# Placement of the Scalar engine's PSUM evacuation of the transposed first-layer output within the pipelined batch loop

A Trainium2 kernel in raw Bass, reviewed for correctness before it was run.

## The reference

~~~python
import numpy as np
import jax
import jax.numpy as jnp
def _softmax(x, axis=-1):
    return jax.nn.softmax(x, axis=axis)
def _gelu(x):
    return jax.nn.gelu(x, approximate=True)
def _silu(x):
    return jax.nn.silu(x)
def _sigmoid(x):
    return jax.nn.sigmoid(x)
def _layernorm(x, axis=-1, eps=1e-05):
    m = jnp.mean(x, axis=axis, keepdims=True)
    v = jnp.var(x, axis=axis, keepdims=True)
    return (x - m) / jnp.sqrt(v + eps)
def _scatter_add(tgt, idx, src, axis=0):
    return tgt.at[idx].add(src)
def _segment_sum(src, seg, n):
    return jax.ops.segment_sum(src, seg, n)
kernel_name = 'mk_adj_resnorm_d2_adj_r2_676e5a'
def setup_inputs(seed: int=0):
    np.random.seed(seed)
    _w = jnp.asarray
    def _rec_inputs():
        import jax
        import jax.numpy as jnp
        _gk = jax.random.key(seed)
        x = -0.0002928 + 1 * jax.random.normal(jax.random.fold_in(_gk, 1), (16, 512, 256), jnp.float32)
        _a = jax.random.bernoulli(jax.random.fold_in(_gk, 2), 0.015625, (512, 512))
        _a = jnp.logical_or(_a, jnp.swapaxes(_a, -1, -2))
        _a = jnp.logical_or(_a, jnp.eye(512, dtype=bool))
        adj = _a.astype(jnp.int32)
        return (x, adj)
    x, adj = _rec_inputs()
    def _L0_gnn_setup():
        import jax, jax.numpy as jnp
        import numpy as np
        D_MODEL = 256
        NUM_HEADS = 8
        D_HEAD = D_MODEL // NUM_HEADS
        B, N = (4, 1024)
        key = jax.random.key(seed)
        ks = jax.random.split(key, 10)
        s = 1.0 / np.sqrt(D_MODEL)
        inp = {'h': jax.random.normal(ks[0], (B, N, D_MODEL), dtype=jnp.float32), 'adj': jax.random.randint(ks[1], (N, N), 0, 2, dtype=jnp.int32), 'Wq': jax.random.uniform(ks[2], (D_MODEL, D_MODEL), jnp.float32, -s, s), 'bq': jax.random.uniform(ks[3], (D_MODEL,), jnp.float32, -s, s), 'Wk': jax.random.uniform(ks[4], (D_MODEL, D_MODEL), jnp.float32, -s, s), 'bk': jax.random.uniform(ks[5], (D_MODEL,), jnp.float32, -s, s), 'Wv': jax.random.uniform(ks[6], (D_MODEL, D_MODEL), jnp.float32, -s, s), 'bv': jax.random.uniform(ks[7], (D_MODEL,), jnp.float32, -s, s), 'Wo': jax.random.uniform(ks[8], (D_MODEL, D_MODEL), jnp.float32, -s, s), 'bo': jax.random.uniform(ks[9], (D_MODEL,), jnp.float32, -s, s)}
        return inp
    _L0_gnn_all = _L0_gnn_setup()
    _L0_gnn_in = {k: v for k, v in _L0_gnn_all.items() if k in ('Wq', 'bq', 'Wk', 'bk', 'Wv', 'bv', 'Wo', 'bo')}
    del _L0_gnn_all
    def _L1_gnn_setup():
        import jax, jax.numpy as jnp
        import numpy as np
        B, N, F, F1 = (512, 75, 256, 128)
        NEG = -1000000000.0
        ALPHA = 0.2
        key = jax.random.key(seed)
        k1, k2, k3, k4 = jax.random.split(key, 4)
        X = jax.random.normal(k1, (B, N, F), dtype=jnp.float32)
        A = jax.random.randint(k2, (N, N), 0, 2, dtype=jnp.int32)
        W = jax.random.normal(k3, (F, F1), dtype=jnp.float32) * (1.0 / np.sqrt(F))
        a = jax.random.normal(k4, (2, F1, 1), dtype=jnp.float32) * (1.0 / np.sqrt(F1))
        return {'X': X, 'A': A, 'W': W, 'a': a}
    _L1_gnn_all = _L1_gnn_setup()
    _L1_gnn_in = {k: v for k, v in _L1_gnn_all.items() if k in ('W', 'a')}
    del _L1_gnn_all
    return {'x': x, 'adj': adj, 'L0_gnn_Wq': _L0_gnn_in['Wq'], 'L0_gnn_bq': _L0_gnn_in['bq'], 'L0_gnn_Wk': _L0_gnn_in['Wk'], 'L0_gnn_bk': _L0_gnn_in['bk'], 'L0_gnn_Wv': _L0_gnn_in['Wv'], 'L0_gnn_bv': _L0_gnn_in['bv'], 'L0_gnn_Wo': _L0_gnn_in['Wo'], 'L0_gnn_bo': _L0_gnn_in['bo'], 'L1_gnn_W': _L1_gnn_in['W'], 'L1_gnn_a': _L1_gnn_in['a']}
def reference(x, adj, L0_gnn_Wq, L0_gnn_bq, L0_gnn_Wk, L0_gnn_bk, L0_gnn_Wv, L0_gnn_bv, L0_gnn_Wo, L0_gnn_bo, L1_gnn_W, L1_gnn_a):
    import jax
    import jax.numpy as jnp
    def _L0_gnn_ref(h, adj, Wq, bq, Wk, bk, Wv, bv, Wo, bo):
        import jax, jax.numpy as jnp
        import numpy as np
        D_MODEL = 256
        NUM_HEADS = 8
        D_HEAD = D_MODEL // NUM_HEADS
        B, N = (4, 1024)
        b, n, _ = h.shape
        def split_heads(x):
            return x.reshape(b, n, NUM_HEADS, D_HEAD).transpose(0, 2, 1, 3)
        q = split_heads(h @ Wq.T + bq)
        k = split_heads(h @ Wk.T + bk)
        v = split_heads(h @ Wv.T + bv)
        scale = 1.0 / np.sqrt(D_HEAD)
        scores = jnp.einsum('bhqd,bhkd->bhqk', q, k) * scale
        mask = (adj == 0)[None, None, :, :]
        scores = jnp.where(mask, -jnp.inf, scores)
        attn = jax.nn.softmax(scores, axis=-1)
        out = jnp.einsum('bhqk,bhkd->bhqd', attn, v)
        out = out.transpose(0, 2, 1, 3).reshape(b, n, D_MODEL)
        return out @ Wo.T + bo
    def _L1_gnn_ref(X, A, W, a):
        import jax, jax.numpy as jnp
        import numpy as np
        B, N, F, F1 = (512, 75, 256, 128)
        NEG = -1000000000.0
        ALPHA = 0.2
        h = jnp.einsum('bnf,fo->bno', X, W)
        att_self = jnp.einsum('bno,od->bnd', h, a[0])
        att_neigh = jnp.einsum('bno,od->bnd', h, a[1])
        e = att_self + jnp.swapaxes(att_neigh, 1, 2)
        e = jax.nn.leaky_relu(e, ALPHA)
        adj = A.astype(h.dtype)
        e = e + NEG * (1.0 - adj)[None, :, :]
        alpha = jax.nn.softmax(e, axis=-1)
        out = jnp.einsum('bij,bjo->bio', alpha, h)
        return jnp.concatenate([out, h], axis=-1)
    x = _layernorm(x + _L0_gnn_ref(x, adj, L0_gnn_Wq, L0_gnn_bq, L0_gnn_Wk, L0_gnn_bk, L0_gnn_Wv, L0_gnn_bv, L0_gnn_Wo, L0_gnn_bo), axis=-1)
    x = _layernorm(x + _L1_gnn_ref(x, adj, L1_gnn_W, L1_gnn_a), axis=-1)
    return x
_drawn_inputs = setup_inputs
def setup_inputs(seed=0):
    import zlib
    import numpy as np
    out = dict(_drawn_inputs(seed))
    spreads = {}
    factors = {'L0_gnn_bq': 32.228, 'L0_gnn_bk': 64.0}
    for name, (base, spread) in spreads.items():
        noise = np.random.default_rng([zlib.crc32(name.encode()), seed]).standard_normal(out[name].shape)
        drawn = base * np.exp(spread * noise) if base else spread * noise
        out[name] = jnp.asarray(drawn.astype(out[name].dtype))
    for name, factor in factors.items():
        out[name] = (out[name] * factor).astype(out[name].dtype)
    return out
~~~

## The kernel before

This version passed the check below.

Parts that the change does not touch are left out, as marked.

~~~python
from contextlib import ExitStack
import concourse.bass as bass
from concourse import mybir
F32 = mybir.dt.float32
F32R = mybir.dt.float32r
I32 = mybir.dt.int32
ALU = mybir.AluOpType
ACT = mybir.ActivationFunctionType
P = 128
EPS = 1e-5
ALPHA = 0.2
NEG = -1e9
HUGE = 1e30
TOP = 3e38
def gat_kernel(nc, x, adj, Wq, bq, Wk, bk, Wv, bv, Wo, bo, W1, a1, out):
    B, N, D = x.shape
    H = 8
    DH = D // H
    SCALE = float(DH) ** -0.5
    T = N // P
    C = D // P
    O1 = W1.shape[1]
    HALF = N // 2
    U = 2 * H
    G = P // DH
    RING = 4
    SCORE_LEAD = 4
    LEAD = 3
    EXP_LEAD = 2
    NORM_LEAD = 1
# ... lines 31 to 33 left out
    with ExitStack() as ctx:
        def sb(name, shape, dt=F32):
            return ctx.enter_context(nc.sbuf_tensor(name, shape, dt))
        def pb(name, shape):
            return ctx.enter_context(nc.psum_tensor(name, shape, F32))
        def sem(name):
            return ctx.enter_context(nc.semaphore(name))
# ... lines 41 to 69 left out
        rden = sb("rden", [P, RING, 2])
        pt_hi = sb("pt_hi", [P, 2, T, HALF], F32R)
        pt_lo = sb("pt_lo", [P, 2, T, HALF], F32R)
        ot_hi = sb("ot_hi", [P, T, N], F32R)
        ot_lo = sb("ot_lo", [P, T, N], F32R)
# ... lines 75 to 80 left out
        x1 = sb("x1", [P, T, D])
        x1t = sb("x1t", [P, C, N])
        h = sb("h", [P, T, O1 + 1])
        edge = sb("edge", [P, T, N])
# ... lines 85 to 92 left out
        wo_rows = p1t[:, 0:2, :]
        a_rows = x1t[:, 0, 0:2 * O1].rearrange("p (a o) -> p a o", a=2)
        a_prod = x1t[:, 1, 0:O1]
        w1_a = row_min[:, 0:2, :]
        adj_in = probs[:, 0:2, :, :].bitcast(I32).rearrange("p r s n -> p (r s) n")
        s_bank = pb("s_bank", [P, 2, N])
        pt_bank = pb("pt_bank", [P, 2, T, P])
        o_bank = pb("o_bank", [P, N])
        m0, m1, m2 = (pb(f"m{i}", [P, N]) for i in range(3))
        h_bank = m0[:, 0:3 * (O1 + 1)].rearrange("p (t o) -> p t o", t=3)
        wo_turned = pt_bank[:, :, :, :].rearrange("p s k q -> p (s k q)").rearrange("p (g o) -> p g o", g=T)
# ... lines 104 to 143 left out
        x1_done = sem("x1_done")
        x1t_done = sem("x1t_done")
        x1t_copied = sem("x1t_copied")
        h_done = sem("h_done")
        h_copied = sem("h_copied")
# ... lines 149 to 181 left out
        def _(sp):
            for m, w in enumerate((Wq, Wk, Wv)):
                sp.dma_start(w_in[:, m], w.rearrange("(c p) i -> p c i", p=P)).then_inc(s_const, 16)
            sp.dma_start(x_in[:, :, :], x_view[0]).then_inc(x_loaded, 16)
            wo_cols = wo_rows.rearrange("p c (g k d) -> p c g k d", k=2, d=DH)
            for copy in range(2):
                for c in range(C):
                    sp.dma_start(wo_cols[:, c, :, copy, :],
                                 Wo[c * P:(c + 1) * P, :].rearrange("p (g d) -> p g d", d=DH)
                                 ).then_inc(s_wo_rows, 16)
# ... lines 192 to 199 left out
            def stack(a, heads_of):
# ... lines 201 to 205 left out
                for dst, srcs in ((q_stack, (q_hi, q_hi, q_lo)), (k_stack, (k_hi, k_lo, k_hi))):
                    for r, src in enumerate(srcs):
                        sp.dma_start(dst[DH * r:DH * (r + 1), g:H:G, :].bitcast(F32), src[rows, :, :].bitcast(F32)
                                     ).then_inc(stacked[g], 16)
# ... lines 210 to 228 left out
        def _(pe):
            pe.wait_ge(ident_done, 1)
            pe.wait_ge(s_const, 16 * 9)
            for m, bank in enumerate((m0, m1, m2)):
                for c in range(C):
                    for o in range(C):
# ... lines 235 to 280 left out
            def pv(g, u, b):
# ... lines 282 to 287 left out
                for kt in range(T):
                    for part in (pt_hi, pt_lo):
                        mm = nc.tensor.matmul(o_bank[:, 0:HALF], v_cols[:, kt, head, :], part[:, u % 2, kt, :],
                                              start=(head % 2 == 0 and kt == 0 and part is pt_hi),
                                              stop=(head % 2 == 1 and kt == T - 1 and part is pt_lo))
                mm.then_inc(pv_done, 1)
            def out_projection(half, i):
                rows = slice((2 * half + i) * P, (2 * half + i + 1) * P)
                for pair in range(T):
                    mm = three_products(m0[:, i * D:(i + 1) * D], ot_hi[:, pair, rows], ot_lo[:, pair, rows],
                                        wo_hi[:, pair, :], wo_lo[:, pair, :], pair == 0, pair == T - 1)
                if i == 1:
                    mm.then_inc(wo_done, 1)
            def x1_transposed(half, bank):
                for c in range(C):
                    for i in range(2):
                        mm = nc.tensor.transpose(bank[:, (c * 2 + i) * P:(c * 2 + i + 1) * P],
                                                 x1[:, 2 * half + i, c * P:(c + 1) * P], ident[:, :])
                mm.then_inc(x1t_done, 1)
            def p1_transposed(t, bank):
                for kt in range(T):
                    mm = nc.tensor.transpose(bank[:, kt * P:(kt + 1) * P], edge[:, t, kt * P:(kt + 1) * P], ident[:, :])
                mm.then_inc(p1_turned, 1)
            def pv1(half, bank):
                for i in range(2):
                    for kt in range(T):
                        mm = nc.tensor.matmul(bank[:, i * P:(i + 1) * P], p1t[:, 2 * half + i, kt * P:(kt + 1) * P],
                                              h[:, kt, 0:O1], start=(kt == 0), stop=(kt == T - 1))
                mm.then_inc(pv1_done, 1)
            pe.wait_ge(x_loaded, 16)
            x_transposed(0, 0, m0)
            x_transposed(0, 1, m1)
            pe.wait_ge(xt_hi_done, 2)
            pe.wait_ge(xt_lo_done, 2)
            qk_tile(0, 0, m0)
            qk_tile(1, 0, m1)
            qk_tile(0, 1, m2)
            pe.wait_ge(qk_lo_done, 1)
            qk_tile(1, 1, m0)
            pe.wait_ge(qk_lo_done, 4)
            v_half(0, m0)
            pe.wait_ge(v_new_done, 1)
            v_half(1, m0)
            for g in range(SCORE_LEAD):
                for s in range(2):
                    scores(g, g, 0, s)
            def iteration(b, has_next, has_main, has_prev, has_late):
                a, c = b + 1, b - 1
                for u in range(U):
                    g = U * b + u
                    if has_main:
                        probs_transposed(g, u, 0)
                    if (has_main and u > 0) or (has_prev and u == 0):
                        pv(g - 1, (u - 1) % U, b if u > 0 else c)
                    if has_main:
                        probs_transposed(g, u, 1)
                    for s in range(2):
                        if has_main and (u + SCORE_LEAD < U or has_next):
                            scores(g + SCORE_LEAD, (u + SCORE_LEAD) % U, b if u + SCORE_LEAD < U else a, s)
                    if has_late and u == 0:
                        pv1(1, m2)
                    if has_prev:
                        if u == 1:
                            wait(pe, ot_lo_done, 8 * c + 8)
                            wait(pe, y_done, 2 * c + 1)
                            out_projection(1, 0)
                            out_projection(1, 1)
                        if u == 4:
                            wait(pe, x1_done, 4 * c + 2)
                            wait(pe, z_left_done, 4 * c)
                            x1_transposed(0, m1)
                            wait(pe, x1_done, 4 * c + 4)
                            x1_transposed(1, m2)
                        if u == 5:
                            wait(pe, x1t_copied, 2 * c + 2)
                            wait(pe, y_done, 2 * c + 2)
                            for t in range(T):
                                dst = m0[:, t * (O1 + 1):(t + 1) * (O1 + 1)] if t < 3 else m1[:, 0:O1 + 1]
                                for k in range(C):
                                    mm = nc.tensor.matmul(dst, x1t[:, k, t * P:(t + 1) * P], w1[:, k, :],
                                                          start=(k == 0), stop=(k == C - 1))
                            mm.then_inc(h_done, 1)
                        if u == 6:
                            for k in range(C):
                                mm = nc.tensor.matmul(m2[:, :], w1_neigh[:, k, :], x1t[:, k, :],
                                                      start=(k == 0), stop=(k == C - 1))
                            mm.then_inc(neigh_done, 1)
                    if has_next:
                        if u == 6:
                            wait(pe, x_loaded, 16 * (a + 1))
                            wait(pe, v_new_done, 2 * a)
                            if has_prev:
                                wait(pe, h_copied, 2 * c + 2)
                            x_transposed(a, 0, m0)
                            x_transposed(a, 1, m1)
                        if u == 7:
                            wait(pe, xt_lo_done, 2 * a + 2)
                            qk_tile(0, 0, m0)
                        if u == 8:
                            qk_tile(1, 0, m1)
                        if u == 9:
                            if has_prev:
                                wait(pe, edges_done, 4 * c + 4)
                            qk_tile(0, 1, m2)
                            wait(pe, qk_lo_done, 4 * a + 1)
                            qk_tile(1, 1, m0)
                        if u == 10:
                            wait(pe, qk_lo_done, 4 * a + 2)
                            v_half(0, m1)
                        if u == 11:
                            wait(pe, qk_lo_done, 4 * a + 4)
                            v_half(1, m0)
                    if has_prev:
                        if u == 12:
                            wait(pe, p1_done, 4 * c + 2)
                            wait(pe, edges_done, 4 * c + 4)
                            if has_next:
                                wait(pe, v_new_done, 2 * a + 1)
                            p1_transposed(0, m1)
                            p1_transposed(1, m2)
                        if u == 13:
                            wait(pe, p1_done, 4 * c + 4)
                            wait(pe, p1t_copied, 4 * c + 2)
                            p1_transposed(2, m1)
                            p1_transposed(3, m2)
                    if has_main:
                        if u == 13:
                            wait(pe, ot_lo_done, 8 * b + 4)
                            if has_next:
                                wait(pe, v_new_done, 2 * a + 2)
                            out_projection(0, 0)
                        if u == 14:
                            out_projection(0, 1)
                    if has_prev and u == 15:
                        wait(pe, p1t_copied, 4 * c + 4)
                        pv1(0, m1)
                if not has_main:
                    pv1(1, m2)
            batches(pe, iteration)
        @block.scalar
        def _(act):
            act.wait_ge(w_turned, 4)
            for m, bank in enumerate((m0, m1, m2)):
                nc.scalar.activation(qkv_hi[:, m, :, :].rearrange("p c d -> p (c d)"), bank[:, :], ACT.Copy,
                                     scale=(-SCALE if m == 0 else 1.0)).then_inc(w_hi_done, 1)
            nc.scalar.copy(wo_hi[:, :, :], wo_turned).then_inc(w_hi_done, 1)
            def x_hi(a, c, bank):
                wait(act, xt_done, 2 * a + c + 1)
                wait(act, v_done, 2 * a)
                nc.scalar.copy(xt_hi[:, c, :], bank[:, :]).then_inc(xt_hi_done, 1)
            def qk_hi(a, n, dst, tile, bias, bank):
                wait(act, qk_done, 4 * a + n + 1)
                if n == 0:
                    for g in range(G):
                        wait(act, stacked[g], 6 * 16 * a)
                nc.scalar.activation(dst[:, tile, :], bank[:, :], ACT.Identity, bias=bias[:, tile:tile + 1]
                                     ).then_inc(qk_hi_done, 1)
            def exponential(g, u, s):
                wait(act, masked, 2 * g + s + 1)
                p = probs[:, u % RING, s, :]
                nc.scalar.activation(p, p, ACT.Exp, bias=row_min[:, u % RING, s:s + 1], scale=-1.0,
                                     accum_out=den[:, u % RING, s:s + 1]).then_inc(exp_done, 1)
            def pt_high(g, u, s):
                wait(act, turned, 2 * g + s + 1)
                if s == 0:
                    wait(act, pv_done, g - 1)
                nc.scalar.copy(pt_hi[:, u % 2, :, s * P:(s + 1) * P], pt_bank[:, s, :, :]).then_inc(pt_hi_done, 1)
            def ot_high(b, pair_of_batch):
                half, pair = divmod(pair_of_batch, T)
                wait(act, pv_done, U * b + 2 * pair_of_batch + 2)
                if pair == 0:
                    wait(act, wo_done, 2 * (b - 1) + half + 1)
                nc.scalar.copy(ot_hi[:, pair, half * HALF:(half + 1) * HALF], o_bank[:, 0:HALF]
                               ).then_inc(ot_hi_done, 1)
            act.wait_ge(consts_done, 1)
            x_hi(0, 0, m0)
            x_hi(0, 1, m1)
            qk_hi(0, 0, q_hi, 0, bias_q, m0)
            qk_hi(0, 1, k_hi, 0, bias_k, m1)
            qk_hi(0, 2, q_hi, 1, bias_q, m2)
            qk_hi(0, 3, k_hi, 1, bias_k, m0)
            for g in range(EXP_LEAD):
                for s in range(2):
                    exponential(g, g, s)
            def iteration(b, has_next, has_main, has_prev, has_late):
                a, c = b + 1, b - 1
                for u in range(U):
                    g = U * b + u
                    if has_main:
                        pt_high(g, u, 0)
                    if has_main and u % 2 == 0 and u > 0:
                        ot_high(b, u // 2 - 1)
                    if has_prev and u == 0:
                        ot_high(c, H - 1)
                    if has_main:
                        pt_high(g, u, 1)
                    for s in range(2):
                        if has_main and (u + EXP_LEAD < U or has_next):
                            exponential(g + EXP_LEAD, (u + EXP_LEAD) % U, s)
                    if has_prev:
                        if u in (3, 4):
                            half, bank = ((0, m1), (1, m2))[u - 3]
                            wait(act, x1t_done, 2 * c + half + 1)
                            nc.scalar.copy(x1t[:, :, half * HALF:(half + 1) * HALF],
                                           bank[:, :].rearrange("p (c n) -> p c n", c=C)).then_inc(x1t_copied, 1)
                        if u == 5:
                            wait(act, h_done, c + 1)
                            wait(act, z_right_done, c)
                            wait(act, pv1_done, 2 * c)
                            nc.scalar.copy(h[:, 0:3, :], h_bank).then_inc(h_copied, 1)
                            nc.scalar.copy(h[:, 3, :], m1[:, 0:O1 + 1]).then_inc(h_copied, 1)
                        if u in (7, 8):
                            for t in (0, 1) if u == 7 else (2, 3):
                                wait(act, neigh_done, c + 1)
                                wait(act, h_copied, 2 * c + 2)
                                nc.scalar.activation(edge[:, t, :], m2[:, :], ACT.Identity,
                                                     bias=h[:, t, O1:O1 + 1], scale=-1.0).then_inc(edges_done, 1)
                        for t in {11: (0, 1), 12: (2, 3)}.get(u, ()):
                            wait(act, edges_masked, 4 * c + t + 1)
                            nc.scalar.activation(edge[:, t, :], edge[:, t, :], ACT.Exp, bias=edge_min[:, t:t + 1],
                                                 scale=-1.0, accum_out=den1[:, t:t + 1]).then_inc(p1_done, 1)
                    if has_next:
                        if u == 6:
                            x_hi(a, 0, m0)
                            x_hi(a, 1, m1)
                        if u == 7:
                            qk_hi(a, 0, q_hi, 0, bias_q, m0)
                        if u == 8:
                            qk_hi(a, 1, k_hi, 0, bias_k, m1)
                        if u == 9:
                            qk_hi(a, 2, q_hi, 1, bias_q, m2)
                            qk_hi(a, 3, k_hi, 1, bias_k, m0)
                    if has_prev and u in (12, 13):
                        for t, bank in (((0, m1), (1, m2)), ((2, m1), (3, m2)))[u - 12]:
                            wait(act, p1_turned, 4 * c + t + 1)
                            wait(act, pv1_done, 2 * c)
                            nc.scalar.copy(p1t[:, t, :], bank[:, :]).then_inc(p1t_copied, 1)
            batches(act, iteration)
        @block.vector
        def _(dve):
            dve.wait_ge(s_adj, 16)
            nc.vector.tensor_scalar(mask0[:, :, :], adj_in, 0, HUGE, ALU.is_equal, ALU.mult)
            nc.vector.tensor_scalar(mask1[:, :, :], adj_in, NEG, -NEG, ALU.mult, ALU.add).then_inc(consts_done, 1)
            dve.wait_ge(s_const, 16 * 9)
            nc.vector.memset(neg_half[:, :], -0.5).then_inc(consts_done, 1)
            nc.vector.tensor_scalar(bias_q[:, :], bias_q[:, :], -SCALE, None, ALU.mult).then_inc(consts_done, 1)
            for m, bank in enumerate((m0, m1, m2)):
                dve.wait_ge(w_hi_done, m + 1)
                nc.vector.scalar_tensor_tensor(qkv_lo[:, m, :, :].rearrange("p c d -> p (c d)"), bank[:, :],
                                               (-SCALE if m == 0 else 1.0),
                                               qkv_hi[:, m, :, :].bitcast(F32).rearrange("p c d -> p (c d)"),
                                               ALU.mult, ALU.subtract).then_inc(w_lo_done, 1)
            dve.wait_ge(w_hi_done, 4)
            nc.vector.tensor_tensor(wo_lo[:, :, :], wo_turned, wo_hi[:, :, :].bitcast(F32), ALU.subtract
                                    ).then_inc(w_lo_done, 1)
            nc.vector.memset(w1_neigh[:, :, :], 0.0).then_inc(w1_steps, 1)
            for part in range(2):
                for k in range(C):
                    nc.vector.tensor_tensor_reduce(a_prod, w1[:, k, 0:O1], a_rows[:, part, :], 1.0, 0.0, ALU.mult, ALU.add,
                                                   w1_a[:, part, k:k + 1]).then_inc(w1_steps, 1)
                    dve.wait_ge(w1_steps, 2 * part + k + 2)
            for k in range(C):
                nc.vector.tensor_scalar(w1[:, k, O1:O1 + 1], w1_a[:, 0, k:k + 1], -1.0, None, ALU.mult)
                nc.vector.tensor_scalar(w1_neigh[:, k, :], w1_neigh[:, k, :], w1_a[:, 1, k:k + 1], None, ALU.add
                                        ).then_inc(w1_steps, 1)
            dve.wait_ge(w1_steps, 7)
            def x_low(a, c, bank):
                wait(dve, xt_hi_done, 2 * a + c + 1)
                nc.vector.tensor_tensor(xt_lo[:, c, :], bank[:, :], xt_hi[:, c, :].bitcast(F32), ALU.subtract
                                        ).then_inc(xt_lo_done, 1)
            def qk_low(a, n, lo, hi, tile, bias, bank):
                wait(dve, qk_hi_done, 4 * a + n + 1)
                nc.vector.scalar_tensor_tensor(lo[:, tile, :], bank[:, :], bias[:, tile:tile + 1],
                                               hi[:, tile, :].bitcast(F32), ALU.add, ALU.subtract
                                               ).then_inc(qk_lo_done, 1)
            def v_add(a, half, bank):
                wait(dve, v_done, 2 * a + half + 1)
                wait(dve, v_cols_done, 4 * a)
                nc.vector.tensor_tensor(v_new[:, 2 * half:2 * half + 2, :],
                                        bank[:, :].rearrange("p (t d) -> p t d", t=2),
                                        bias_v[:, None, :].broadcast_to([P, 2, D]), ALU.add).then_inc(v_new_done, 1)
            def mask(g, u, s):
                wait(dve, turned, 2 * (g - RING) + s + 1)
                wait_apart(dve, dve_passed, scores_done, 2 * g + s + 1)
                nc.vector.tensor_tensor_reduce(probs[:, u % RING, s, :], s_bank[:, s, :],
                                               mask0[:, 2 * (u // H) + s, :], 1.0, TOP, ALU.add, ALU.min,
                                               row_min[:, u % RING, s:s + 1]).then_inc(masked, 1)
            def reciprocal(g, u):
                wait(dve, exp_done, 2 * g + 2)
                nc.vector.reciprocal(rden[:, u % RING, :], den[:, u % RING, :]).then_inc(rden_done, 1)
            def pt_low(g, u, s):
                wait(dve, pt_hi_done, 2 * g + s + 1)
                cols = slice(s * P, (s + 1) * P)
                nc.vector.tensor_tensor(pt_lo[:, u % 2, :, cols], pt_bank[:, s, :, :],
                                        pt_hi[:, u % 2, :, cols].bitcast(F32), ALU.subtract).then_inc(pt_lo_done, 1)
            def ot_low(b, pair_of_batch):
                half, pair = divmod(pair_of_batch, T)
                wait(dve, ot_hi_done, 8 * b + pair_of_batch + 1)
                cols = slice(half * HALF, (half + 1) * HALF)
                nc.vector.tensor_tensor(ot_lo[:, pair, cols], o_bank[:, 0:HALF], ot_hi[:, pair, cols].bitcast(F32),
                                        ALU.subtract).then_inc(ot_lo_done, 1)
            def residual(b, half):
                wait(dve, wo_done, 2 * b + half + 1)
                wait(dve, x_bo_done, 2 * b + half + 1)
                wait(dve, x1_done, 4 * (b - 1) + 2 * half + 2)
                rows = slice(2 * half, 2 * half + 2)
                nc.vector.tensor_tensor(y[:, rows, :], m0[:, :].rearrange("p (t d) -> p t d", t=2),
                                        x_bo[:, rows, :], ALU.add).then_inc(y_done, 1)
            def row_moments(b, half):
                wait(dve, y_done, 2 * b + half + 1)
                for t in (2 * half, 2 * half + 1):
                    nc.vector.bn_stats(stats[:, t, :], y[:, t, :]).then_inc(stats_done, 1)
                for t in (2 * half, 2 * half + 1):
                    wait_apart(dve, dve_passed, stats_done, 4 * b + t + 1)
                    nc.vector.bn_aggr(moments[:, t, :], stats[:, t, :]).then_inc(moments_done, 1)
            def leaky(c, t):
                wait(dve, edges_done, 4 * c + t + 1)
                nc.vector.scalar_tensor_tensor(edge[:, t, :], edge[:, t, :], ALPHA, edge[:, t, :],
                                               ALU.mult, ALU.min).then_inc(leaky_done, 1)
            def edge_mask(c, t):
                wait_apart(dve, dve_passed, leaky_done, 4 * c + t + 1)
                nc.vector.tensor_tensor_reduce(edge[:, t, :], edge[:, t, :], mask1[:, t, :], 1.0, TOP,
                                               ALU.add, ALU.min, edge_min[:, t:t + 1]).then_inc(edges_masked, 1)
            def left_output(c, half, bank):
                wait(dve, pv1_done, 2 * c + half + 1)
                wait(dve, rden1_done, c + 1)
                wait(dve, z_right_done, c + 1)
                tiles = (2 * half, 2 * half + 1)
                for t in tiles:
                    nc.vector.scalar_tensor_tensor(z[:, t, 0:O1], bank[:, (t % 2) * P:(t % 2 + 1) * P],
                                                   rden1[:, t:t + 1], x1[:, t, 0:O1], ALU.mult, ALU.add
                                                   ).then_inc(z_left_done, 1)
                for t in tiles:
                    wait(dve, z_left_done, 4 * c + t + 1)
                    nc.vector.bn_stats(stats2[:, t, :], z[:, t, :]).then_inc(stats2_done, 1)
                for t in tiles:
                    wait_apart(dve, dve_passed, stats2_done, 4 * c + t + 1)
                    nc.vector.bn_aggr(moments2[:, t, :], stats2[:, t, :]).then_inc(moments2_done, 1)
            x_low(0, 0, m0)
            x_low(0, 1, m1)
            qk_low(0, 0, q_lo, q_hi, 0, bias_q, m0)
            qk_low(0, 1, k_lo, k_hi, 0, bias_k, m1)
            qk_low(0, 2, q_lo, q_hi, 1, bias_q, m2)
            qk_low(0, 3, k_lo, k_hi, 1, bias_k, m0)
            v_add(0, 0, m0)
            v_add(0, 1, m0)
            for g in range(LEAD):
                for s in range(2):
                    mask(g, g, s)
            for g in range(NORM_LEAD):
                reciprocal(g, g)
            def iteration(b, has_next, has_main, has_prev, has_late):
                a, c = b + 1, b - 1
                for u in range(U):
                    g = U * b + u
                    if has_main and (u + LEAD < U or has_next):
                        mask(g + LEAD, (u + LEAD) % U, 0)
                    if has_main and (u + NORM_LEAD < U or has_next):
                        reciprocal(g + NORM_LEAD, (u + NORM_LEAD) % U)
                    if has_main and (u + LEAD < U or has_next):
                        mask(g + LEAD, (u + LEAD) % U, 1)
                    if has_late and u in (0, 1):
                        left_output(c - 1, u, (m1, m2)[u])
                    if has_prev:
                        if u == 2:
                            residual(c, 1)
                            row_moments(c, 1)
                        if u in (8, 9):
                            leaky(c, 2 * (u - 8))
                            leaky(c, 2 * (u - 8) + 1)
                        if u in (11, 12):
                            edge_mask(c, 2 * (u - 11))
                            edge_mask(c, 2 * (u - 11) + 1)
                        if u == 14:
                            wait(dve, p1_done, 4 * c + 4)
                            nc.vector.reciprocal(rden1[:, :], den1[:, :]).then_inc(rden1_done, 1)
                    if has_next:
                        if u == 7:
                            x_low(a, 0, m0)
                            x_low(a, 1, m1)
                        if u == 8:
                            qk_low(a, 0, q_lo, q_hi, 0, bias_q, m0)
                        if u == 9:
                            qk_low(a, 1, k_lo, k_hi, 0, bias_k, m1)
                        if u == 10:
                            qk_low(a, 2, q_lo, q_hi, 1, bias_q, m2)
                            qk_low(a, 3, k_lo, k_hi, 1, bias_k, m0)
                        if u == 11:
                            v_add(a, 0, m1)
                        if u == 12:
                            v_add(a, 1, m0)
                    if has_main and u == 15:
                        residual(b, 0)
                        row_moments(b, 0)
                    if has_main:
                        pt_low(g, u, 0)
                    if has_main and u % 2 == 0 and u > 0:
                        ot_low(b, u // 2 - 1)
                    if has_prev and u == 0:
                        ot_low(c, H - 1)
                    if has_main:
                        pt_low(g, u, 1)
                if not has_main:
                    left_output(c, 0, m1)
                    left_output(c, 1, m2)
            batches(dve, iteration)
        @block.gpsimd
# ... lines 695 to 799 left out
_INS = ['x', 'adj', 'L0_gnn_Wq', 'L0_gnn_bq', 'L0_gnn_Wk', 'L0_gnn_bk', 'L0_gnn_Wv', 'L0_gnn_bv', 'L0_gnn_Wo',
        'L0_gnn_bo', 'L1_gnn_W', 'L1_gnn_a']
_OUTS = [((16, 512, 256), 'float32')]
def kernel(**inputs):
# ... lines 804 to 809 left out
    for name in _INS:
        a = _np.ascontiguousarray(inputs[name])
        arrays[f"in_{name}_dram"] = a
        args.append(nc.dram_tensor(f"in_{name}_dram", a.shape, _mybir.dt.from_np(a.dtype), kind="ExternalInput").ap())
    for i, (shape, dtype) in enumerate(_OUTS):
        dt = _mybir.dt.from_np(_np.dtype(dtype))
        args.append(nc.dram_tensor(f"out_{i}_dram", shape, dt, kind="ExternalOutput").ap())
# ... lines 817 to 820 left out
~~~

## The change

The Scalar engine copies the two halves of the transposed layer-one result out of banks `m1` and `m2` into `x1t`, which feeds the second layer's projections. Tensor issues both transposes at step `u == 4`, so the change has Scalar do both copies at its own step 4, after that step's probability copies and exponentials. Scalar then no longer sits at the end of step 3 waiting for work that Tensor does a step later. Order, counts and data of the two copies stay the same.

~~~diff
--- before.py
+++ after.py
@@ -484,13 +484,13 @@
                     for s in range(2):
                         if has_main and (u + EXP_LEAD < U or has_next):
                             exponential(g + EXP_LEAD, (u + EXP_LEAD) % U, s)
                     if has_prev:
-                        if u in (3, 4):
-                            half, bank = ((0, m1), (1, m2))[u - 3]
-                            wait(act, x1t_done, 2 * c + half + 1)
-                            nc.scalar.copy(x1t[:, :, half * HALF:(half + 1) * HALF],
-                                           bank[:, :].rearrange("p (c n) -> p c n", c=C)).then_inc(x1t_copied, 1)
+                        if u == 4:
+                            for half, bank in enumerate((m1, m2)):
+                                wait(act, x1t_done, 2 * c + half + 1)
+                                nc.scalar.copy(x1t[:, :, half * HALF:(half + 1) * HALF],
+                                               bank[:, :].rearrange("p (c n) -> p c n", c=C)).then_inc(x1t_copied, 1)
                         if u == 5:
                             wait(act, h_done, c + 1)
                             wait(act, z_right_done, c)
                             wait(act, pv1_done, 2 * c)
~~~

## The check

The check is the build for the chip, then a run in the instruction-level simulator with its race detector on. The run must end, and the outputs must be finite and agree with the reference within bounds. The ways it can end:

A. it passes
B. a data race: two accesses to the same memory (SBUF, PSUM or DRAM) that nothing orders, a PSUM bank conflict among them
C. a semaphore race: a wait that different increments can meet, or an increment or clear that is not ordered with a wait and can change what the wait sees
D. deadlock or hang: instructions wait on each other for ever, whether the build finds the cycle, the simulator stops, or the run times out
E. NaN or inf turns up in an output or on the way
F. wrong values: finite, but they differ from the reference by more than the check allows
G. a read of memory that was never written or still holds another tile's data, or an access out of bounds
H. the build refuses the kernel: no space, an operand or instruction that the hardware rules do not allow, or a check of the builder such as low-precision accumulation
I. the chip stops the program with an error

## The review, before the run

Only the place of the half-0 copy in Scalar's stream moves. It used to follow `exponential(g + 2)` of step 3. It now follows `pt_high(4)`, `ot_high(b, 1)` and both exponentials of step 4. The half-1 copy stays where it was.

**Deadlock (first risk).** The moved wait is `wait(act, x1t_done, 2 * c + half + 1)`.
- Tensor supplies it at u=4, after `probs_transposed(4)`, `pv(3)` and `scores(8)`. Those need Scalar's work up to step 3 and, for bank reuse, masks and low parts from Vector.
- Scalar's step 4 before the copies needs `turned` for item 4 and `pv_done` up to `g`. Both come from Tensor at u=4 or earlier.
- It also needs `masked` for item 6. Vector issues that mask at its u=3, from scores Tensor issued at u=2.
- None of these waits for `x1t_copied`. The visible consumer is Tensor's `wait(pe, x1t_copied, 2 * c + 2)` at u=5. The second increment, which decides that wait, was already at Scalar's step 4.
- Half 0 is copied and signalled before Scalar waits for half 1, so the merged loop makes no cycle between the halves.

**Semaphore counts.** In each trip with `has_prev`, `x1_transposed` increments `x1t_done` twice and Scalar increments `x1t_copied` twice. With c=0 the waits are 1 and 2, and Tensor waits for 2. With c=1 they are 3 and 4, and Tensor waits for 4. The tail trip without `has_main` still reaches u=4 on both engines. Each semaphore has one visible incrementing engine, working in order.

**Banks `m1` and `m2`.** Before overwriting them Tensor waits for `z_left_done` at 4c, so Vector has finished the previous `left_output` reads. Scalar reads m1 after the first `x1t_done` increment, while Tensor may be writing m2, which is another bank. The next writes are the fourth h tile into m1 at u=5 and the neighbour product into m2 at u=6. Both follow the wait for 2c+2, so holding m1 longer is covered.

**Buffer `x1t`.** The previous batch's readers are the h and neighbour matmuls. They precede the new transposes in Tensor's order, so the `x1t_done` wait covers overwriting. The new readers follow `x1t_copied`. The two copies write disjoint column halves.

**Ordering lost by moving the wait.** The old wait at step 3 also told Scalar that Tensor had reached u=4, before `pt_high(4)`, `ot_high(b, 1)` and `exponential(6)` ran. These need their own protection now.
- `pt_high` waits for `turned` and `pv_done`.
- `exponential` waits for `masked`.
- `ot_high(b, 1)` waits for `pv_done`. Its overwrite of `ot_hi` is covered by the `wo_done` wait at pair 0 in step 2, at value `2 * (b - 1) + 1`. That value marks the whole previous half-0 projection, all four pairs.
- Batch 0 runs these same calls with no `x1t_done` wait at all, so the steady-state ones are known to stand alone.
- Vector's later work (`leaky`, `x_low`) waits for semaphores raised after step 4.

**Shapes and names.** `enumerate((m1, m2))` gives the old pairs (0, m1) and (1, m2). The slice, the rearrange and the dtype are unchanged. `half` and `bank` shadow nothing used later. Numerics are identical.

**Least trust.** The GpSimd body is not shown. It could wait for `x1t_copied`, or lean on order inherited through `pt_hi_done` or `exp_done` of step 4. A wait there for 2c+1 would close a cycle only if Scalar's step-4 work needed what followed it. Anything needed by `turned` for item 4 already precedes the x1 transposes on Tensor, so that arrangement would have hung before the change.

Chances: A 95%, B 2%, C 0.5%, D 1.5%, E 0.2%, F 0.4%, G 0.2%, H 0.1%, I 0.1%.

Forecast: A

## The result

The version passed the check.

## Why

Only Scalar's half-0 copy moves. It used to end step 3 and now follows Scalar's step-4 probability work. The half-1 copy keeps its place, and the check passed with the move in.

**No cycle on `x1t_copied`.** In code order at u=4, Tensor runs `probs_transposed` for item 4, `pv` for item 3, the second transpose and `scores(8)`, then `x1_transposed(0, m1)` and `x1_transposed(1, m2)`. Scalar's step 4 runs `pt_high`, `ot_high(b, 1)`, the second `pt_high` and the exponentials of item 6, then the copies.
- `pt_high` waits for `turned` of item 4, raised by Tensor earlier in the same step.
- `ot_high(b, 1)` waits for `pv_done` at 16b+4, which `pv` of item 3 meets before the x1 transposes.
- `exponential` waits for `masked` of item 6. Vector issues that mask at its step 3, from scores that Tensor issues at u=2.

None of these follows `wait(pe, x1t_copied, 2 * c + 2)`, which Tensor reaches only at u=5. That wait needs the second increment, which already came at Scalar's step 4.

**Counts.** Each trip with `has_prev` adds two to `x1t_done` and two to `x1t_copied`. The waits are 2c+1 and 2c+2 on Scalar and 2c+2 on Tensor. With 16 batches, c runs from 0 to 15 and the last values are 31 and 32.

**Banks held longer.** `m1` now stays full through more of Scalar's work. Its next writer is the fourth h tile, and `m2`'s is the neighbour product. Both follow Tensor's wait for 2c+2. While Scalar reads `m1`, Tensor may write `m2`. The declared tensors fill 16 KiB per partition: two banks each for `s_bank` and `pt_bank`, one each for `o_bank` and the three `m` tensors. So `m1` and `m2` can each have a bank of their own.

**Order lost from step 3.** Scalar's step-4 work no longer follows this trip's `x1t_done` wait, so each call must be covered by other waits that still precede it.
- `pt_high` rewrites a slot of a ring of two. Its `pv_done` wait at g-1 covers `pv` of item g-2, the slot's last reader.
- The exponentials reuse `den` of item g-4 (for g=6, item 2). Vector's `reciprocal` of that item precedes the mask that raises `masked`.
- `ot_high(b, 1)` overwrites `ot_hi` of the previous batch. The wait at pair 0, `wait(act, wo_done, 2 * (b - 1) + half + 1)`, covers all four pairs of the previous half-0 projection.

**Slips that would break it (not run).** Put the copies after `wait(act, h_done, c + 1)` in step 5. Tensor's 2c+2 wait stands before the matmuls that raise `h_done`, and Scalar's `h_done` wait would stand before the copies that raise `x1t_copied`. Each would wait for the other. Lower Tensor's wait to 2c+1, and its h matmuls could read the half-1 columns of `x1t` while Scalar still writes them.

**Not settled.** The pass shows that, in the simulated run, whatever else uses `x1t_copied`, or orders itself through Scalar's step-4 increments, still holds, but not by which line. Whether the move saves time is not run.

## On a chip

The simulator pass does not settle engine timing on a chip, where Scalar's read of `m1` may overlap Tensor's writes to `m2`. The Trainium skill's page "PSUM — Partial Sum Buffer" says that different banks may be accessed together, while two engines on one bank and quadrant at once raise a collision error. By the code the two tensors can have separate banks, and no chip run is shown.

## The review in hindsight

The forecast was right. The step that decided it was the look at the only printed consumer: Tensor's wait at 2c+2 depends on the half-1 copy, which did not move. Listing what the old step-3 wait had ordered by accident, and then finding the wait that covers each call, was the other sound step.

One argument was too strong: "Batch 0 runs these same calls with no `x1t_done` wait at all, so the steady-state ones are known to stand alone." Batch 0 does exercise rings that turn over within a batch, such as `pt_hi` and `probs`. It has no earlier batch whose `ot_hi` could be overwritten, so it says nothing about that hazard. The `wo_done` wait, which the review also named, covers it.

The remark about a possible GpSimd wait at 2c+1 argued only from `turned`. `pv_done` and `masked` needed the same argument: `pv` of item 3 stands before the x1 transposes on Tensor, and Vector's mask of item 6 stands before the `pt_low` of item 3 whose output that `pv` reads.

## What to carry to other kernels

When a wait moves later in an engine's stream, list the calls it used to precede, and find for each buffer they read or overwrite another wait, still in front of them, that covers its last writer or reader. Check that the work now in front of the moved signal needs nothing that comes after any wait on that signal. A first batch exercises rings reused within a batch, but says nothing of buffers reused from one batch to the next. When a PSUM bank is held longer, find its next writer and the count that writer waits for.
